# A change to a kernel

A Trainium2 kernel in raw Bass. Each change is traced through the code before it is run; then its result is given, and at the end why.

## The inputs

From the reference program:

~~~python
kernel_name = 'mk_gnn_preln_d2_gnn_r16_6123b6'
~~~

The reference program's inputs, by name, type and shape:

~~~text
x: float32 [3125, 256]
src: int32 [100000]
dst: int32 [100000]
edge_weight: float32 [100000]
L0_gnn_W1: float32 [256, 256]
L0_gnn_b1: float32 [256]
L0_gnn_g1: float32 [256]
L0_gnn_be1: float32 [256]
L0_gnn_W2: float32 [256, 256]
L0_gnn_b2: float32 [256]
L0_gnn_g2: float32 [256]
L0_gnn_be2: float32 [256]
L0_gnn_Wp: float32 [256, 256]
L0_gnn_bp: float32 [256]
L1_gnn_W1: float32 [256, 512]
L1_gnn_attn_l1: float32 [8, 64]
L1_gnn_attn_r1: float32 [8, 64]
L1_gnn_W2: float32 [512, 256]
L1_gnn_attn_l2: float32 [1, 256]
L1_gnn_attn_r2: float32 [1, 256]
~~~

## The kernel

This version passes the check below. Parts that the changes do not touch are left out, as marked.

~~~python
from contextlib import ExitStack
import concourse.bass as bass
from concourse import mybir
F32 = mybir.dt.float32
I32 = mybir.dt.int32
BF16 = mybir.dt.bfloat16
F8 = mybir.dt.float8e4
ALU = mybir.AluOpType
ACT = mybir.ActivationFunctionType
AX = mybir.AxisListType.X
P = 128
N = 3125
NB = 25
NP = NB * P
LAST = N - (NB - 1) * P
E = 100000
CH = 256
NC = 391
EP = NC * CH
# ... lines 20 to 25 stand in the diff
BIG = 1.0e30
EPS = 1e-5
class Eng:
    def __init__(self, sem):
        self.sem, self.n, self.q, self.seen = sem, 0, [], {}
    def need(self, *toks):
        for t in toks:
            if t is None:
                continue
            sem, v = t
            if self.seen.get(id(sem), 0) < v:
                self.seen[id(sem)] = v
                self.q.append(lambda e, sem=sem, v=v: e.wait_ge(sem, v))
    def do(self, f, *toks):
        self.need(*toks)
        self.n += 1
        self.q.append(lambda e: f(e).then_inc(self.sem, 1))
        return self.sem, self.n
# ... lines 44 to 49 left out
class Landing:
    def __init__(self, sem):
        self.sem, self.n = sem, 0
    def go(self, eng, f, *toks):
        eng.need(*toks)
        self.n += 16
        eng.q.append(lambda e: f(e).then_inc(self.sem, 16))
        return self.sem, self.n
def program(nc, x, src, dst, ew, w1, b1, g1, be1, w2, b2, g2, be2, wp, bp,
            gw1, al1, ar1, gw2, al2, ar2, out):
    ctx = ExitStack()
    with ctx:
        def sb(name, shape, dt=F32):
            return ctx.enter_context(nc.sbuf_tensor(name, shape, dt))
        def psum(name, shape):
            return ctx.enter_context(nc.psum_tensor(name, shape, F32))
        def sem(name):
            return ctx.enter_context(nc.semaphore(name))
        def dram(name, shape, dt=F32):
            return nc.dram_tensor(name, shape, dt).ap()
        V, T, A, G, S = (Eng(sem(f"s_{n}")) for n in "vtags")
        lands = {}
        def land(name):
            if name not in lands:
                lands[name] = Landing(sem(f"l_{name}"))
            return lands[name]
        t0 = dram("t0", [NP, D])
        t1 = dram("t1", [NP, D])
        t2 = dram("t2", [NP, 2 * D])
        t3 = dram("t3", [NP, D])
        el_d = dram("el_d", [NP, 8])
        el2_d = dram("el2_d", [NP, 1])
# ... lines 82 to 92 stand in the diff
        a0 = sb("a0", [P, 13000])
        a1 = sb("a1", [P, NB, D])
        xres = sb("xres", [P, NB, D])
# ... lines 96 to 109 stand in the diff
        wps = sb("wps", [P, 2, D])
        gw1s = sb("gw1s", [P, 2, 528])
        gw2s = sb("gw2s", [P, 4, 258])
        vec = sb("vec", [P, 7, D])
        att1 = a0[:, 6400:7424].rearrange("p (i n) -> p i n", i=2)
        att2 = a0[:, 7424:7936].rearrange("p (i n) -> p i n", i=2)
        iota = sb("iota", [P, P])
        iotab = sb("iotab", [P, P], BF16)
        ident = sb("ident", [P, P])
# ... lines 119 to 129 stand in the diff
        exb = sb("exb", [P, 8, 16])
        yt = sb("yt", [P, 2, 512])
        stat = sb("stat", [P, NB, 6])
        mv = sb("mv", [P, NB, 2])
        rstd = sb("rstd", [P, NB])
        nmr = sb("nmr", [P, NB])
        nmu = sb("nmu", [P, NB])
# ... lines 137 to 144 left out
        cin = sb("cin", [P, 2, 8])
        ps = psum("ps", [P, 8 * 512])
        pbig = [ps[:, 1024 * i:1024 * (i + 1)] for i in range(3)]
        tp = [ps[:, 512 * i:512 * (i + 1)] for i in (4, 5)]
        mp = [ps[:, 512 * i:512 * (i + 1)] for i in (6, 7)]
        def bc(ap, shape):
            return ap.to_broadcast(shape)
# ... lines 152 to 158 stand in the diff
        c_id = G.do(lambda e: e.affine_select(out=ident[:, :], in_=ident[:, :], compare_op=ALU.not_equal, fill=1.0, base=0,
                                              pattern=[[-1, P]], channel_multiplier=1), c_z)
        c_on = G.do(lambda e: e.memset(ones[:, :], 1.0))
        c_zu = G.do(lambda e: e.memset(upper[:, :], 0.0))
        c_up = G.do(lambda e: e.affine_select(out=upper[:, :], in_=upper[:, :], compare_op=ALU.is_ge, fill=1.0, base=0,
                                              pattern=[[-1, P]], channel_multiplier=1), c_zu)
        ce = G.do(lambda e: e.memset(ends[:, 0:1], -1))
# ... lines 166 to 172 stand in the diff
            for lo, p0, pn in ((0, 0, P - 1), (EFULL, P - 1, 1)):
                n = J if pn > 1 else E - EFULL
                lt = land(name).go(S, lambda e, lo=lo, p0=p0, pn=pn, n=n: e.dma_start(
                    t[p0:p0 + pn, 0:n], d[lo:lo + pn * n].rearrange("(p n) -> p n", n=n)), dep)
            return lt
# ... lines 178 to 190 stand in the diff
        for t, d in ((w1s, w1), (w2s, w2), (wps, wp)):
            d_wt = land("wt").go(S, lambda e, t=t, d=d: e.dma_start(t[:, :, :], d.rearrange("(k p) n -> p k n", p=P)))
        land("wt").go(S, lambda e: e.dma_start(gw1s[:, :, 0:512], gw1.rearrange("(k p) n -> p k n", p=P)))
        land("wt").go(S, lambda e: e.dma_start(gw2s[:, :, 0:D], gw2.rearrange("(k p) n -> p k n", p=P)))
        for i, d in enumerate((b1, g1, be1, b2, g2, be2, bp)):
            d_wt = land("wt").go(S, lambda e, i=i, d=d: e.dma_start(vec[:, i, :], d.rearrange("(o n) -> o n", o=1).to_broadcast([P, D])))
        for i, d in enumerate((al1, ar1)):
            land("att").go(S, lambda e, i=i, d=d: e.dma_start(
# ... lines 199 to 206 left out
        def scale(b, dep):
# ... lines 208 to 212 left out
            for i in range(NB + max(lag for lag, _ in stages)):
                for lag, f in sorted(stages, key=lambda st: -st[0]):
                    if 0 <= i - lag < NB:
                        f(i - lag)
        GRP = 5
        def store(t, name, b, tok):
            if b % GRP == GRP - 1:
                return land(name).go(S, lambda e: e.dma_start(
                    t[(b - GRP + 1) * P:(b + 1) * P, :].rearrange("(b p) n -> p b n", p=P), a1[:, b - GRP + 1:b + 1, :]), tok)
            return None
        K0 = {}
        def first_stats(b):
            K0[b] = scale(b, stats(b, xres[:, b, :], d_x))
        def first_norm(b):
            K0["a"] = norm(b, a1[:, b, :], xres[:, b, :], ACT.Relu, K0[b])
            store(t0, "t0", b, K0["a"])
        pipeline((0, first_stats), (2, first_norm))
        cnt = small[:, 0:NB]
        junk = a3[:, 0:J]
        c0 = V.do(lambda e: e.memset(cnt, 0.0))
        for b in range(1, NB):
# ... lines 234 to 295 stand in the diff
                k = s // P
                e.load(regs["b"], br[k:k + 1, s % P:s % P + 4])
            return e.snap(regs["b"][s % 4], min_val=0, max_val=NB - 1)
        def chunk_of(e, s):
            if s % 4 == 0:
                if "c" not in regs:
                    regs["c"] = [e.alloc_register(f"rc{i}") for i in range(4)]
# ... lines 303 to 346 stand in the diff
                t = None
# ... lines 348 to 383 stand in the diff
        dn = [0]
        tfree, yfree = [None, None], {}
        pfree = [None] * 8
        def bank(i):
            return ps[:, 512 * i:512 * (i + 1)]
        def turn(inp, K, y, slot, dep, shift=0.0):
# ... lines 390 to 397 left out
        def multiply(y, slot, K, ws, Nc, dep, pb, extra=0):
# ... lines 399 to 409 left out
        a1f = a1[:, :, :].rearrange("p b n -> p (b n)")
# ... lines 411 to 446 left out
        sti = a0[:, 10100:10100 + J].bitcast(I32)
        trb = [a0[:, o:o + 448].bitcast(BF16).rearrange("p (g e) -> p g e", e=P) for o in (10900, 12490)]
        M = {}
        jobs = []
        def job(f):
            jobs.append(f)
        def zeros():
            z = V.do(lambda e: e.memset(zer, -BIG), v_reg)
            hz = h_d.rearrange("e h -> (e h)").rearrange("(p n) -> p n", p=P)
            for i in range(4):
                land("hz").go(S, lambda e, i=i: e.dma_start(hz[:, 2 * J * i:2 * J * (i + 1)], zer), z)
            M["hz"] = land("hz").go(S, lambda e: e.dma_start(h2_d.rearrange("e h -> (e h)").rearrange("(p n) -> p n", p=P), zer[:, 0:J]), z)
            land("dp").go(S, lambda e: e.dma_start(dpn, edp_d[0:EP].rearrange("(p n) -> p n", n=J)), d_edp, v_reg)
# ... lines 460 to 469 stand in the diff
            def f():
                v = V.do(lambda e: e.tensor_tensor(ftmp[:, 0:n], g[:, k, 0:n], at[:, i, :], ALU.mult), d_wt, d_att, M.get("f"))
                M["f"] = V.do(lambda e: e.tensor_reduce(g[:, k, c:c + H], ftmp[:, 0:n].rearrange("p (h d) -> p h d", h=H), AX, ALU.add), v)
            return f
        for i in range(2):
            for k in range(2):
                job(fold(gw1s, att1, k, i, 512, 512 + 8 * i, 8))
# ... lines 477 to 479 left out
            def f():
                M["q", id(q)] = V.do(lambda e: e.tensor_tensor(q[:, :], dst_n[:, :], d, ALU.is_equal), M["dp"])
            return f
        def neg(o, q):
            def f():
                M["q", id(o)] = V.do(lambda e: e.tensor_scalar(o[:, :], q[:, :], BIG, -BIG, ALU.mult, ALU.add), M["q", id(q)])
            return f
        def least(i, q):
            def f():
                M["fl"] = V.do(lambda e: e.tensor_reduce(acol[:, i:i + 1], q[:, :], AX, ALU.min), M["q", id(q)])
            return f
        def passing():
# ... lines 492 to 496 left out
            M["pas"] = V.do(lambda e: e.memset(ct[:, 1, P:P + 1], -BIG))
        job(same(negh, dpn))
        job(same(negt, dnn))
        job(neg(negh, negh))
        job(neg(negt, negt))
        for i, q in enumerate((negh, negt)):
            job(least(i, q))
        job(passing)
        def source_bits(op, n, o):
            def f():
                v = V.do(lambda e: e.tensor_scalar(sti, src_n[:, :], n, None, op), M.get("b"), M["fl"])
                M["b"] = M["bits", n] = V.do(lambda e: e.tensor_copy(o, sti), v)
            return f
        def source_rows(o, n, w, g0, g1):
            def f():
                for g in range(g0, g1):
                    m = min(P, J - P * g)
                    t = T.do(lambda e, g=g, m=m: e.transpose(mp[1][0:m, P * (g - g0):P * (g - g0 + 1)], o[:, P * g:P * g + m], ident[:, :]),
                             M["bits", n], M.get("t"))
                for g in range(g0, g1):
                    m = min(P, J - P * g)
                    v = V.do(lambda e, g=g, m=m: e.tensor_copy(trb[w][0:m, g, :], mp[1][0:m, P * (g - g0):P * (g - g0 + 1)]), t, M.get("p"))
                M["t"] = v
# ... lines 520 to 523 left out
        def rows_out(w, d):
            def f():
                land("tr").go(S, lambda e: e.dma_start(d[0:6 * P, :].rearrange("(g j) e -> j g e", j=P), trb[w][:, 0:6, :]), M["t"])
                M["tr"] = land("tr").go(S, lambda e: e.dma_start(d[6 * P:16 * NG, :], trb[w][0:16 * NG - 6 * P, 6, :]))
            return f
        job(pad)
        for w, (op, n, o, d) in enumerate(((ALU.bitwise_and, 127, slo, trlo_d), (ALU.arith_shift_right, 7, shi, trhi_d))):
            job(source_bits(op, n, o))
# ... lines 532 to 544 stand in the diff
        v_dg = V.do(lambda e: e.tensor_copy(deg[:, :], mp[0][:, 0:NB]), hst["t"])
        pfree[6], pfree[7] = v_dg, M["t"]
        def where_edges_begin():
            T.do(lambda e: e.matmul(mp[0][:, 0:NB], ones[:, :], deg[:, :], start=True, stop=True), v_dg, pfree[6])
            t = T.do(lambda e: e.matmul(mp[1][:, 0:NB], upper[:, :], deg[:, :], start=True, stop=True), c_up, pfree[7])
            v = V.do(lambda e: e.tensor_copy(small[:, 0:NB], mp[0][:, 0:NB]), t)
            v = V.do(lambda e: e.tensor_tensor_scan(small[:, 32:32 + NB], ones[:, 0:NB], small[:, 0:NB], 0.0, ALU.mult, ALU.add), v)
            v = V.do(lambda e: e.tensor_tensor(small[:, 64:64 + NB], small[:, 32:32 + NB], small[:, 0:NB], ALU.subtract), v)
# ... lines 553 to 558 left out
        def conv_stages(tok, ws, ib, last, R, lags):
# ... lines 560 to 563 left out
            def bias(b):
# ... lines 565 to 578 left out
        d_t1 = land("t1").sem, land("t1").n
# ... lines 580 to 583 left out
        def one_hots(s):
# ... lines 585 to 590 left out
            l = land(f"ob{u}").go(S, lambda e: e.dma_start(obb[:, u, 0:16 * P], trlo_d[16 * g:16 * g + 16, :].rearrange("j e -> (j e)").rearrange(
                "(o n) -> o n", o=1).to_broadcast([P, 16 * P])), d_tr, otf["b"][u], v_ob)
            for t in range(4):
                l = land(f"ob{u}").go(S, lambda e, t=t: e.dma_start(
                    obb[25 * t:25 * t + 25, u, 16 * P:GW].rearrange("k (q e) -> k q e", e=P),
                    trhi_d[16 * g + t:16 * g + 16:4, :].rearrange("(o q) e -> o q e", o=1).to_broadcast([25, 4, P])))
            V.do(lambda e: e.tensor_scalar(obo[:, u, 0:16 * P], obb[:, u, 0:16 * P], pidx[:, :], None, ALU.is_equal, saturate=False), l, c_pi, otf["o"][u])
            v = V.do(lambda e: e.tensor_scalar(obo[:, u, 16 * P:GW], obb[:, u, 16 * P:GW], kidx[:, :], None, ALU.not_equal, saturate=False), M["k"])
# ... lines 599 to 605 stand in the diff
        A.need(*otf["o"])
        R = {}
        stage = a3[:, 0:2048].rearrange("p (u n) -> p u n", n=512)
        sfree = [None] * 4
        def turn_w(b):
            R["yw", b] = turn(a1[:, b, :], 2, ysl(2), 2, R["g", b])
        def starts(H, b, er, hd, tok):
            return land(f"sc{H}").go(G, lambda e: e.indirect_dma_start(
# ... lines 614 to 649 left out
        def carry(o, H, ways, dep):
            last = None
# ... lines 652 to 663 left out
            for w in ways:
                last = V.do(lambda e, w=w: e.tensor_copy(cin[:, w, 0:H], mp[w][:, 256:256 + H]), t1_[w])
            return last
        tbl = sb("tbl", [P, 3, 200], BF16)
        def lookup(H, elv, el_sb, groups, dep, more):
            el = el_sb.rearrange("p b h -> p h b")
            W = H * NB
# ... lines 671 to 685 left out
            cnt, t_last = [0], [None]
            def part(g, u, q, m, l):
                b = cnt[0] % 3
                cnt[0] += 1
                pp = pbig[b][:, 0:per * stride].rearrange("p (t w) -> p t w", w=stride)
# ... lines 691 to 711 left out
        def attention(H, eld, elsem, el_sb, hd, exd_flat, d, groups, look):
# ... lines 713 to 723 left out
                def f():
                    K["e", first, h] = sweep(erv, erv, negh, h, -BIG if first else cin[:, 0, h:h + 1])(*([K["l"]] if first else [K["ec"]]))
# ... lines 726 to 728 left out
            def el_sweep(h, c0, c1):
                def f():
                    ini = fv[:, c0 - 1, h:h + 1] if c0 else -BIG
                    K["f", h] = sweep(fv, elv, negh, h, ini, False, c0, c1)(K.get(("f", h)), *K.get("done", (V.n and (V.sem, V.n),)))
# ... lines 733 to 741 left out
            for c0, c1 in zip([0] + cuts[:-1], cuts):
                for h in range(H):
                    later(c1, el_sweep(h, c0, c1))
            toks, t_end = lookup(H, elv, el_sb, groups, look, more)
            while more:
                more.pop(0)[1]()
            g = None
            for j in range(16 * groups, J):
                g = land(f"eg{H}").go(G, lambda e, j=j: e.indirect_dma_start(
                    out=elv[:, j, :], out_offset=None, in_=eld,
                    in_offset=bass.IndirectOffsetOnAxis(ap=src_n[:, j:j + 1], axis=0)), elsem)
            V.need(*toks, g)
            K["done"] = (toks[0],)
            hf = J * H // 2
            halves = ((0, hf), (hf, J * H))
            le = []
            v_er = K["e", False, H - 1]
            G.need(g, *toks)
            for x, y in halves:
                g1_ = G.do(lambda e, x=x, y=y: e.tensor_tensor(flat[3][:, x:y], flat[0][:, x:y], flat[1][:, x:y], ALU.add), v_er, t_end)
                le.append(g1_)
            c0 = cuts[-1] if cuts else 0
# ... lines 764 to 783 left out
            for (x, y), p, q in zip(halves, le, lm):
                v = V.do(lambda e, x=x, y=y: e.tensor_tensor(flat[0][:, x:y], flat[0][:, x:y], flat[1][:, x:y], ALU.subtract), p, q)
                a = A.do(lambda e, x=x, y=y: e.activation(flat[2][:, x:y], flat[0][:, x:y], ACT.Exp), v)
                l = land(f"exs{H}").go(S, lambda e, x=x, y=y: e.dma_start(exd_flat[:, x:y], flat[2][:, x:y]), a)
            return l, a, (g_free,), v
        S.need(c)
        d_ex, a, v_free, v_sub = attention(8, el_d, d_el, elr[:, :, 0:8], h_d,
                            ex_d.rearrange("c p f -> (c p f)").rearrange("(p n) -> p n", p=P), R["sc"], 36, t2_land)
        acc1 = a0[:, :]
# ... lines 793 to 799 stand in the diff
        etmp = a3[:, 0:4096].rearrange("p (u n) -> p u n", n=512)
        v0 = v
        R = {}
        def elu(b):
            u = 2 * (b % 4)
            full = a13[:, b, 0:512]
            blk = full.rearrange("p (h d) -> p h d", h=8)
# ... lines 807 to 811 left out
        def elu2(b):
            u = 2 * (b % 4)
            full = a13[:, b, 0:512]
# ... lines 815 to 817 left out
        def keep2(b):
# ... lines 819 to 821 left out
            pfree[6 + b % 2], pfree[1] = a, R["c"]
            R["sc"] = starts(1, b, elr[:, b, 1:2], h2_d, R["c"])
            store(t3, "t3", b, a)
        pipeline((0, elu), (1, elu2), (2, turn2), (4, product2), (5, keep2))
        c = R["c"]
        d_t3 = land("t3").sem, land("t3").n
        d_el2 = land("el2").go(S, lambda e: e.dma_start(el2_d.rearrange("(b p) h -> p b h", p=P), elr[:, :, 0:1], allow_slow_non_contiguous=True), c)
# ... lines 829 to 840 stand in the diff
        v0 = v
        for b in range(NB):
            v = V.do(lambda e, b=b: e.scalar_tensor_tensor(out=a1[:, b, :], in0=a23[:, b, 0:D], scalar=deg[:, b:b + 1], in1=xres[:, b, :],
                                                           op0=ALU.mult, op1=ALU.add), v0)
            if b < NB - 1 and b % 6 == 5:
                land("out").go(S, lambda e, b=b: e.dma_start(out[(b - 5) * P:(b + 1) * P, :].rearrange("(b p) n -> p b n", p=P),
# ... lines 847 to 869 left out
def kernel(**inputs):
# ... lines 871 to 876 left out
    for name in _INS:
        a = _np.ascontiguousarray(inputs[name])
        arrays[f"in_{name}_dram"] = a
        args.append(nc.dram_tensor(f"in_{name}_dram", a.shape, _mybir.dt.from_np(a.dtype), kind="ExternalInput").ap())
    for i, (shape, dtype) in enumerate(_OUTS):
        dt = _mybir.dt.from_np(_np.dtype(dtype))
        args.append(nc.dram_tensor(f"out_{i}_dram", shape, dt, kind="ExternalOutput").ap())
# ... lines 884 to 887 left out
~~~

## The check

Each version is built for the chip and then run in the instruction-level simulator with its race detector on. The run must end, and the outputs must be finite and agree with the reference within bounds. A version can fail by a data race, a semaphore race, a deadlock, NaN or inf, wrong values, a read of memory that it has not written, or a refusal by the build. The simulator fills memory that was never written with NaN and refuses most reads of bytes that still belong to an earlier tile.

## Change 1, to the kernel above

~~~diff
--- before.py
+++ after.py
@@ -20,6 +20,9 @@
 J = EP // P
 EFULL = (P - 1) * J
 NS = E // CH + NB
+N1 = EP // P
+NS1 = E // P + NB
+SLOT = 264
 NG = (J + 15) // 16
 GW = 20 * P
 D = 256
@@ -82,11 +85,9 @@
         h_d = dram("h_d", [EP, 8])
         h2_d = dram("h2_d", [EP, 1])
         ex_d = dram("ex_d", [NC, P, 16])
-        ex2_d = dram("ex2_d", [NC, P, 2])
-        es_d = dram("es_d", [NC, CH], I32)
-        ed_d = dram("ed_d", [NC, CH], I32)
+        ex2_d = dram("ex2_d", [N1, P])
+        tab_d = dram("tab_d", [N1, 3 * P], I32)
         edp_d = dram("edp_d", [EP + 2], I32)
-        ewt_d = dram("ewt_d", [NC, CH])
         trlo_d = dram("trlo_d", [16 * NG, P], BF16)
         trhi_d = dram("trhi_d", [16 * NG, P], BF16)
         ot_d = dram("ot_d", [P, NG * GW], F8)
@@ -96,14 +97,16 @@
         a3 = sb("a3", [P, 6400])
         src_n = sb("src_n", [P, J], I32)
         dst_n = sb("dst_n", [P, J], I32)
-        w_n = a3[:, 1000:1000 + J]
+        last = sb("last", [1, 3 * P], I32)
         negh = sb("negh", [P, J])
         negt = sb("negt", [P, J])
-        dl = sb("dl", [P, 2, 512])
+        dl1 = sb("dl1", [P, 896])
+        wsl = sb("wsl", [P, 896])
+        src1 = sb("src1", [P, 896], I32)
         ndl = sb("ndl", [P, 2, 512])
-        wsl = sb("wsl", [P, 2, 512])
         srci = sb("srci", [P, 2, 512], I32)
         br = sb("br", [4, P], I32)
+        br1 = sb("br1", [7, P], I32)
         cr = sb("cr", [4, P], I32)
         w1s = sb("w1s", [P, 2, D])
         w2s = sb("w2s", [P, 2, D])
@@ -119,11 +122,11 @@
         ones = sb("ones", [P, P])
         upper = sb("upper", [P, P])
         ioc = sb("ioc", [P, 32])
-        sio = sb("sio", [P, 4])
+        sio = sb("sio", [P, 7])
         pidx = sb("pidx", [P, 1])
         kidx = sb("kidx", [P, 1])
         small = sb("small", [P, 512])
-        smalli = sb("smalli", [P, 64], I32)
+        smalli = sb("smalli", [P, 80], I32)
         ends = sb("ends", [1, 2], I32)
         oh = sb("oh", [P, 4, 2, P])
         oht = sb("oht", [P, 2, P])
@@ -152,7 +155,7 @@
         c_i = G.do(lambda e: e.iota(iota[:, :], [[1, P]], base=0, channel_multiplier=0, allow_small_or_imprecise_dtypes=True))
         c_ib = G.do(lambda e: e.iota(iotab[:, :], [[1, P]], base=0, channel_multiplier=0, allow_small_or_imprecise_dtypes=True))
         c_ic = G.do(lambda e: e.iota(ioc[:, :], [[1, 32]], base=0, channel_multiplier=0, allow_small_or_imprecise_dtypes=True))
-        c_s = G.do(lambda e: e.iota(sio[:, :], [[P, 4]], base=0, channel_multiplier=1, allow_small_or_imprecise_dtypes=True))
+        c_s = G.do(lambda e: e.iota(sio[:, :], [[P, 7]], base=0, channel_multiplier=1, allow_small_or_imprecise_dtypes=True))
         c_pi = G.do(lambda e: e.iota(pidx[:, :], [[1, 1]], base=0, channel_multiplier=1, allow_small_or_imprecise_dtypes=True))
         c_mh = G.do(lambda e: e.memset(mhalf[:, :], -0.5))
         c_z = G.do(lambda e: e.memset(ident[:, :], 0.0))
@@ -166,7 +169,8 @@
         ce = G.do(lambda e: e.memset(ends[:, 1:2], 5000), ce)
         m1 = V.do(lambda e: e.memset(dst_n[:, :], 4000))
         m2 = V.do(lambda e: e.memset(src_n[:, :], 0))
-        m3 = V.do(lambda e: e.memset(w_n, 0.0))
+        V.do(lambda e: e.memset(last[:, :], 0))
+        m3 = V.do(lambda e: e.memset(last[:, P:2 * P], 4000), (V.sem, V.n))
         m4 = V.do(lambda e: e.memset(xres[:, NB - 1, :], 0.0))
         def nat(t, d, name, dep):
             lt = None
@@ -178,13 +182,17 @@
         d_dst = nat(dst_n, dst, "dst", m1)
         half = 12
         d_x = land("x").go(S, lambda e: e.dma_start(xres[:, 0:half, :], x[0:half * P, :].rearrange("(b p) n -> p b n", p=P)))
+        full = E // P
+        for i, d in enumerate((src, dst, ew)):
+            o = tab_d if i < 2 else tab_d.bitcast(F32)
+            land("tab").go(S, lambda e, i=i, d=d, o=o: e.dma_start(o[0:full, P * i:P * (i + 1)], d[0:full * P].rearrange("(c k) -> c k", k=P)))
+            lo_ = last[:, P * i:P * i + E - full * P]
+            lo_ = lo_ if i < 2 else lo_.bitcast(F32)
+            d_last = land("last").go(S, lambda e, d=d, lo_=lo_: e.dma_start(lo_, d[full * P:E].rearrange("(o n) -> o n", o=1)), m3)
+        d_tab = land("tab").go(S, lambda e: e.dma_start(tab_d[full:N1, :], last[:, :]), d_last)
         d_src = nat(src_n, src, "src", m2)
-        d_w = nat(w_n, ew, "w", m3)
         land("x").go(S, lambda e: e.dma_start(xres[:, half:NB - 1, :], x[half * P:(NB - 1) * P, :].rearrange("(b p) n -> p b n", p=P)))
         d_x = land("x").go(S, lambda e: e.dma_start(xres[0:LAST, NB - 1, :], x[(NB - 1) * P:N, :]), m4)
-        d_ed = land("ed").go(S, lambda e: e.dma_start(ed_d.rearrange("c k -> (c k)").rearrange("(p n) -> p n", n=J), dst_n[:, :]), d_dst)
-        d_es = land("es").go(S, lambda e: e.dma_start(es_d.rearrange("c k -> (c k)").rearrange("(p n) -> p n", n=J), src_n[:, :]), d_src)
-        d_ew = land("ewt").go(S, lambda e: e.dma_start(ewt_d.rearrange("c k -> (c k)").rearrange("(p n) -> p n", n=J), w_n), d_w)
         land("edp").go(S, lambda e: e.dma_start(edp_d[1:EP + 1].rearrange("(p n) -> p n", n=J), dst_n[:, :]), d_dst)
         land("edp").go(S, lambda e: e.dma_start(edp_d[0:1].rearrange("(p n) -> p n", n=1), ends[:, 0:1]), ce)
         d_edp = land("edp").go(S, lambda e: e.dma_start(edp_d[EP + 1:EP + 2].rearrange("(p n) -> p n", n=1), ends[:, 1:2]), ce)
@@ -234,62 +242,59 @@
             c0 = V.do(lambda e, b=b: e.tensor_scalar(junk, dst_n[:, :], float(P * b), None, ALU.is_lt, ALU.add,
                                                      accum_out=small[:, b:b + 1]), d_dst, c0)
         eb = T.do(lambda e: e.matmul(tp[0][:, 0:NB], ones[:, :], cnt, start=True, stop=True), c0, c_on)
-        v = V.do(lambda e: e.tensor_copy(smalli[:, 0:NB], tp[0][:, 0:NB]), eb)
-        v = V.do(lambda e: e.tensor_scalar(smalli[:, 32:32 + NB], smalli[:, 0:NB], 8, None, ALU.arith_shift_right), v)
-        v = V.do(lambda e: e.tensor_copy(small[:, 32:32 + NB], smalli[:, 32:32 + NB]), v)
-        v = V.do(lambda e: e.tensor_tensor(small[:, 64:64 + NB], small[:, 32:32 + NB], ioc[:, 0:NB], ALU.add), v, c_ic)
-        cmp = small[:, 128:128 + 96].rearrange("p (k b) -> p k b", k=4)
-        v = V.do(lambda e: e.tensor_tensor(cmp, bc(sio[:, :].rearrange("p (k o) -> p k o", o=1), [P, 4, 24]),
-                                           bc(small[:, 65:65 + 24].rearrange("p (o b) -> p o b", o=1), [P, 4, 24]),
-                                           ALU.is_ge), v, c_s)
-        bs = small[:, 256:260]
-        cs = small[:, 260:264]
-        nbs = small[:, 264:268]
-        v = V.do(lambda e: e.tensor_reduce(bs, cmp, AX, ALU.add), v)
-        V.do(lambda e: e.tensor_scalar(nbs, bs, -128.0, None, ALU.mult), v)
-        v = V.do(lambda e: e.tensor_tensor(cs, sio[:, :], bs, ALU.subtract), v)
-        v = V.do(lambda e: e.tensor_scalar(cs, cs, float(NC - 1), None, ALU.min), v)
-        v_ci = V.do(lambda e: e.tensor_copy(smalli[:, 60:64], cs), v)
-        rows = {}
-        for i, (name, d, dep) in enumerate((("rs", es_d, d_es), ("rd", ed_d, d_ed), ("rw", ewt_d, d_ew))):
-            o = a0[:, 1024 * i:1024 * (i + 1)]
-            o = o.bitcast(I32) if i < 2 else o
-            for k in range(4):
-                rows[name] = land(name).go(G, lambda e, o=o, k=k, d=d: e.indirect_dma_start(
-                    out=o[:, CH * k:CH * (k + 1)], out_offset=None, in_=d,
-                    in_offset=bass.IndirectOffsetOnAxis(ap=smalli[:, 60 + k:61 + k], axis=0)), dep, v_ci)
-        rsf = a0[:, 3072:4096]
-        rdf = a0[:, 4096:5120]
-        v_rs = V.do(lambda e: e.tensor_copy(rsf, a0[:, 0:1024].bitcast(I32)), rows["rs"])
-        v_rd = None
-        for k in range(4):
-            v_rd = V.do(lambda e, k=k: e.tensor_scalar(rdf[:, CH * k:CH * (k + 1)], a0[:, 1024 + CH * k:1024 + CH * (k + 1)].bitcast(I32),
-                                                       small[:, 264 + k:265 + k], None, ALU.add), rows["rd"], v)
-        w = [None, None, None, None]
-        n = 0
+        v_cnt = V.do(lambda e: e.tensor_copy(smalli[:, 0:NB], tp[0][:, 0:NB]), eb)
+        def plan(sh, n, top, o, ci, dep):
+            v = V.do(lambda e: e.tensor_scalar(smalli[:, 32:32 + NB], smalli[:, 0:NB], sh, None, ALU.arith_shift_right), dep)
+            v = V.do(lambda e: e.tensor_copy(small[:, 32:32 + NB], smalli[:, 32:32 + NB]), v)
+            v = V.do(lambda e: e.tensor_tensor(small[:, 64:64 + NB], small[:, 32:32 + NB], ioc[:, 0:NB], ALU.add), v, c_ic)
+            cmp = small[:, 128:128 + 24 * n].rearrange("p (k b) -> p k b", k=n)
+            v = V.do(lambda e: e.tensor_tensor(cmp, bc(sio[:, 0:n].rearrange("p (k o) -> p k o", o=1), [P, n, 24]),
+                                               bc(small[:, 65:65 + 24].rearrange("p (o b) -> p o b", o=1), [P, n, 24]),
+                                               ALU.is_ge), v, c_s)
+            bs, cs, nbs = (small[:, o + 8 * i:o + 8 * i + n] for i in range(3))
+            v = V.do(lambda e: e.tensor_reduce(bs, cmp, AX, ALU.add), v)
+            V.do(lambda e: e.tensor_scalar(nbs, bs, -128.0, None, ALU.mult), v)
+            v = V.do(lambda e: e.tensor_tensor(cs, sio[:, 0:n], bs, ALU.subtract), v)
+            v = V.do(lambda e: e.tensor_scalar(cs, cs, float(top - 1), None, ALU.min), v)
+            return V.do(lambda e: e.tensor_copy(smalli[:, ci:ci + n], cs), v)
+        v_ci = plan(7, 7, N1, 304, 60, v_cnt)
+        rows = a0[:, 0:2688].bitcast(I32).rearrange("p (k w) -> p k w", k=7)
+        for k in range(7):
+            r_in = land("rows").go(G, lambda e, k=k: e.indirect_dma_start(
+                out=rows[:, k, :], out_offset=None, in_=tab_d,
+                in_offset=bass.IndirectOffsetOnAxis(ap=smalli[:, 60 + k:61 + k], axis=0)), d_tab, v_ci)
+        rsf = a0[:, 2688:3584]
+        rdf = a0[:, 3584:4480]
+        v_rs = V.do(lambda e: e.tensor_copy(rsf.rearrange("p (k w) -> p k w", k=7), rows[:, :, 0:P]), r_in)
+        for k in range(7):
+            v_rd = V.do(lambda e, k=k: e.tensor_scalar(rdf[:, P * k:P * (k + 1)], rows[:, k, P:2 * P], small[:, 320 + k:321 + k], None, ALU.add), v_ci)
         banks = tp + mp
-        tabs = []
-        for f, dep, tab in ((rsf, v_rs, srci), (rdf, v_rd, dl), (a0[:, 2048:3072], rows["rw"], wsl)):
-            for j in range(2):
-                bk = banks[n % 4]
-                for k in range(4):
-                    t = T.do(lambda e, f=f, j=j, k=k, bk=bk: e.transpose(
-                        bk[:, P * k:P * (k + 1)], f[:, CH * k + j:CH * (k + 1):2], ident[:, :]), dep, c_id, w[n % 4], v)
-                w[n % 4] = V.do(lambda e, tab=tab, j=j, bk=bk: e.tensor_copy(tab[:, j, :], bk[:, :]), t)
-                tabs.append(w[n % 4])
-                n += 1
-        v_tab = tabs[-1]
-        v_ndl = V.do(lambda e: e.tensor_scalar(ndl[:, :, :], dl[:, :, :], -1.0, None, ALU.mult), v_tab)
-        for i, (q, tab) in enumerate(((bs, br), (cs, cr))):
-            t = T.do(lambda e, q=q, i=i: e.transpose(banks[i][0:4, 0:P], q, ident[:, :]), v_tab)
-            v_reg = V.do(lambda e, i=i, tab=tab: e.tensor_copy(tab[:, :], banks[i][0:4, 0:P]), t)
+        bank_free = [None] * 4
+        used = [0]
+        rwf = a0[:, 0:2688].rearrange("p (k w) -> p k w", k=7)[:, :, 2 * P:3 * P]
+        parts = ((lambda k: rsf[:, P * k:P * (k + 1)], v_rs, src1), (lambda k: rdf[:, P * k:P * (k + 1)], v_rd, dl1),
+                 (lambda k: rwf[:, k, :], v_rd, wsl))
+        def to_slots(f, dep, tab):
+            for k0, k1 in ((0, 4), (4, 7)):
+                i = used[0] % 4
+                used[0] += 1
+                for k in range(k0, k1):
+                    t = T.do(lambda e, k=k, i=i, k0=k0: e.transpose(banks[i][:, P * (k - k0):P * (k - k0 + 1)], f(k), ident[:, :]), dep, c_id, bank_free[i], v_cnt)
+                bank_free[i] = slot_copy(tab, i, k0, k1, t)
+            return bank_free[i]
+        def slot_copy(tab, i, k0, k1, t):
+            return V.do(lambda e: e.tensor_copy(tab[:, P * k0:P * k1], banks[i][:, 0:P * (k1 - k0)]), t)
+        for f, dep, tab in parts:
+            v_tab = to_slots(f, dep, tab)
+        t = T.do(lambda e: e.transpose(banks[0][0:7, 0:P], small[:, 304:311], ident[:, :]), v_tab)
+        v_reg = V.do(lambda e: e.tensor_copy(br1[:, :], banks[0][0:7, 0:P]), t)
         NR = 6
         ring_free = [None] * 8
         oh_free = [None] * 4
         ps_free = [None] * 3
         ex_free = [None] * 8
         regs = {}
-        def block_of(e, s):
+        def block_of(e, s, br):
             if s % 4 == 0:
                 if "b" not in regs:
                     regs["b"] = [e.alloc_register(f"rb{i}") for i in range(4)]
@@ -303,44 +308,72 @@
                 k = s // P
                 e.load(regs["c"], cr[k:k + 1, s % P:s % P + 4])
             return e.snap(regs["c"][s % 4], min_val=0, max_val=NC - 1)
-        def aggregate(name, table, mode, acc, start, side=None, ahead=None):
-            F = 512 if mode == "heads" else 256
-            W = {"weights": 256, "heads": 520, "one": 257}[mode]
-            nr = NR
-            exd = {"heads": ex_d, "one": ex2_d}.get(mode)
-            ew_ = 16 if mode == "heads" else 2
+        NR1 = 24
+        ring1 = [None] * NR1
+        oh1_free = [None] * 8
+        ps1_free = [None] * 6
+        def aggregate(table, W, acc, start, side=None, ahead=None, weights=None):
+            def gather(s):
+                return land(f"g{s % NR1}").go(G, lambda e: e.indirect_dma_start(
+                    out=a3[:, SLOT * (s % NR1):SLOT * (s % NR1) + D], out_offset=None, in_=table,
+                    in_offset=bass.IndirectOffsetOnAxis(ap=src1[:, s:s + 1], axis=0)), ring1[s % NR1], ahead or start, v_tab)
+            early = [gather(s) for s in range(NR1)] if weights else []
+            ready = weights() if weights else v_tab
+            pend = []
+            done = start
+            for s in range(NS1):
+                r, so = s % NR1, s % 8
+                buf = a3[:, SLOT * r:SLOT * r + W]
+                g_in = early[s] if s < len(early) else gather(s)
+                o = oh[:, so // 2, so % 2, :]
+                ok = V.do(lambda e, s=s, o=o: e.tensor_scalar(o, iota[:, :], dl1[:, s:s + 1], wsl[:, s:s + 1], ALU.is_equal, ALU.mult),
+                          ready, c_i, oh1_free[so])
+                if len(pend) == 4:
+                    done = pend.pop(0)()
+                pp = ps[:, 512 * (s % 6):512 * (s % 6) + W]
+                t = T.do(lambda e, pp=pp, o=o, buf=buf: e.matmul(pp, o, buf, start=True, stop=True), ok, g_in, ps1_free[s % 6])
+                ring1[r] = oh1_free[so] = t
+                def evac(s=s, t=t, pp=pp):
+                    def add(e):
+                        b = block_of(e, s, br1)
+                        d = acc[:, bass.ds(b * W, W)]
+                        return e.tensor_tensor(d, d, pp, ALU.add)
+                    tok = V.do(add, t, done, v_reg)
+                    ps1_free[s % 6] = tok
+                    return tok
+                pend.append(evac)
+                if side is not None and s % 2 == 0:
+                    side(s // 2)
+            for f in pend:
+                done = f()
+            return done
+        def aggregate_heads(table, acc, start, ahead):
+            F, W = 512, 520
             pend = []
             done = start
             for s in range(NS):
-                r = s % nr
+                r = s % NR
                 buf = [a3[:, (2 * r + k) * 512:(2 * r + k) * 512 + F] for k in range(2)]
-                if exd is not None:
-                    q = s % 8
-                    x_in = land(f"ex{q}").go(S, lambda e, s=s, q=q: e.dma_start(
-                        exb[:, q, 0:ew_], exd[bass.ds(chunk_of(e, s), 1), :, :].rearrange("o p f -> (o p) f")), ex_free[q], start, v_reg)
+                q = s % 8
+                x_in = land(f"ex{q}").go(S, lambda e, s=s, q=q: e.dma_start(
+                        exb[:, q, :], ex_d[bass.ds(chunk_of(e, s), 1), :, :].rearrange("o p f -> (o p) f")), ex_free[q], start, v_slots2)
                 for k in range(2):
                     g_in = land(f"g{r}").go(G, lambda e, s=s, k=k, buf=buf: e.indirect_dma_start(
                         out=buf[k], out_offset=None, in_=table,
-                        in_offset=bass.IndirectOffsetOnAxis(ap=srci[:, k, s:s + 1], axis=0)), ring_free[r], ahead or start, v_tab)
+                        in_offset=bass.IndirectOffsetOnAxis(ap=srci[:, k, s:s + 1], axis=0)), ring_free[r], ahead or start, v_slots2)
                 so = s % 4
                 oks = []
                 for k in range(2):
                     o = oh[:, so, k, :]
-                    if mode == "heads":
-                        a = A.do(lambda e, s=s, k=k: e.activation(oht[:, k, :], iota[:, :], ACT.Abs, bias=ndl[:, k, s:s + 1]),
-                                 v_ndl, c_i, oh_free[so])
-                        ok = A.do(lambda e, k=k, o=o: e.activation(o, oht[:, k, :], ACT.Relu, bias=1.0, scale=-1.0), a)
-                    else:
-                        sc = wsl[:, k, s:s + 1] if mode == "weights" else exb[:, s % 8, k:k + 1]
-                        ok = V.do(lambda e, s=s, k=k, o=o, sc=sc: e.tensor_scalar(o, iota[:, :], dl[:, k, s:s + 1], sc, ALU.is_equal, ALU.mult),
-                                  v_tab, c_i, oh_free[so], x_in if exd is not None else None)
+                    a = A.do(lambda e, s=s, k=k: e.activation(oht[:, k, :], iota[:, :], ACT.Abs, bias=ndl[:, k, s:s + 1]),
+                             v_slots2, c_i, oh_free[so])
+                    ok = A.do(lambda e, k=k, o=o: e.activation(o, oht[:, k, :], ACT.Relu, bias=1.0, scale=-1.0), a)
                     oks.append(ok)
-                if mode == "heads":
-                    for k in range(2):
-                        bv = buf[k].rearrange("p (h d) -> p h d", h=8)
-                        mk = V.do(lambda e, k=k, bv=bv, s=s: e.tensor_tensor(
-                            bv, bv, bc(exb[:, s % 8, 8 * k:8 * k + 8].rearrange("p (h o) -> p h o", o=1), [P, 8, 64]), ALU.mult), g_in, x_in)
-                        oks.append(mk)
+                for k in range(2):
+                    bv = buf[k].rearrange("p (h d) -> p h d", h=8)
+                    mk = V.do(lambda e, k=k, bv=bv, s=s: e.tensor_tensor(
+                        bv, bv, bc(exb[:, s % 8, 8 * k:8 * k + 8].rearrange("p (h o) -> p h o", o=1), [P, 8, 64]), ALU.mult), g_in, x_in)
+                    oks.append(mk)
                 if len(pend) == 2:
                     done = pend.pop(0)()
                 pp = pbig[s % 3]
@@ -348,36 +381,22 @@
                 for k in range(2):
                     t = T.do(lambda e, pp=pp, so=so, k=k, buf=buf: e.matmul(pp[:, 0:F], oh[:, so, k, :], buf[k], start=(k == 0), stop=(k == 1)),
                              *oks, g_in, ps_free[s % 3])
-                if mode != "weights":
-                    for k in range(2):
-                        rhs = exb[:, s % 8, 8 * k:8 * k + 8] if mode == "heads" else ones[:, 0:1]
-                        off = 512 if mode == "heads" else 256
-                        t = T.do(lambda e, pp=pp, so=so, k=k, rhs=rhs, off=off: e.matmul(
-                            pp[:, 512:512 + W - off], oh[:, so, k, :], rhs, start=(k == 0), stop=(k == 1)), x_in)
+                for k in range(2):
+                    rhs, off = exb[:, s % 8, 8 * k:8 * k + 8], 512
+                    t = T.do(lambda e, pp=pp, so=so, k=k, rhs=rhs, off=off: e.matmul(
+                        pp[:, 512:512 + W - off], oh[:, so, k, :], rhs, start=(k == 0), stop=(k == 1)), x_in)
                 ring_free[r] = t
                 oh_free[so] = t
-                if exd is not None:
-                    ex_free[s % 8] = t
+                ex_free[s % 8] = t
                 def evac(s=s, t=t, pp=pp):
                     def add(e):
-                        b = block_of(e, s)
+                        b = block_of(e, s, br)
                         d = acc[:, bass.ds(b * W, W)]
-                        if mode == "one":
-                            d = acc[:, bass.ds(b * W, 256)]
-                            return e.tensor_tensor(d, d, pp[:, 0:256], ALU.add)
                         return e.tensor_tensor(d, d, pp[:, 0:W], ALU.add)
-                    tok = V.do(add, t, done, v_reg)
-                    if mode == "one":
-                        def add2(e):
-                            b = e.snap(regs["b"][s % 4], min_val=0, max_val=NB - 1)
-                            d = acc[:, bass.ds(b * W + 256, 1)]
-                            return e.tensor_tensor(d, d, pp[:, 512:513], ALU.add)
-                        tok = V.do(add2)
+                    tok = V.do(add, t, done, v_slots2)
                     ps_free[s % 3] = tok
                     return tok
                 pend.append(evac)
-                if side is not None:
-                    side(s)
             for f in pend:
                 done = f()
             return done
@@ -460,10 +479,10 @@
             M["dp"] = land("dp").go(S, lambda e: e.dma_start(dnn, edp_d[2:EP + 2].rearrange("(p n) -> p n", n=J)), d_edp, v_reg)
         job(zeros)
         def k_index():
-            v = V.do(lambda e: e.tensor_scalar(small[:, 300:303], ioc[:, 1:4], 25.0, None, ALU.mult), c_ic)
-            v = V.do(lambda e: e.tensor_tensor(small[:, 304:307], bc(pidx[:, :], [P, 3]), small[:, 300:303], ALU.is_ge), v, c_pi)
-            v = V.do(lambda e: e.tensor_reduce(small[:, 308:309], small[:, 304:307], AX, ALU.add), v)
-            M["k"] = V.do(lambda e: e.scalar_tensor_tensor(out=kidx[:, :], in0=small[:, 308:309], scalar=-25.0, in1=pidx[:, :],
+            v = V.do(lambda e: e.tensor_scalar(small[:, 480:483], ioc[:, 1:4], 25.0, None, ALU.mult), c_ic)
+            v = V.do(lambda e: e.tensor_tensor(small[:, 484:487], bc(pidx[:, :], [P, 3]), small[:, 480:483], ALU.is_ge), v, c_pi)
+            v = V.do(lambda e: e.tensor_reduce(small[:, 488:489], small[:, 484:487], AX, ALU.add), v)
+            M["k"] = V.do(lambda e: e.scalar_tensor_tensor(out=kidx[:, :], in0=small[:, 488:489], scalar=-25.0, in1=pidx[:, :],
                                                            op0=ALU.mult, op1=ALU.add), v)
         job(k_index)
         def fold(g, at, k, i, n, c, H):
@@ -532,13 +551,48 @@
             job(source_rows(o, n, w, 0, 4))
             job(source_rows(o, n, w, 4, 7))
             job(rows_out(w, d))
+        rows2 = a0[:, 6400:9472].bitcast(I32).rearrange("p (k u w) -> p k u w", k=4, u=2)
+        rf2 = a0[:, 9472:10496].rearrange("p (k w) -> p k w", k=4)
+        def plan2():
+            M["ci2"] = plan(8, 4, NC, 336, 67, v_cnt)
+            for k in range(4):
+                M["r2"] = land("rows").go(G, lambda e, k=k: e.indirect_dma_start(
+                    out=a0[:, 6400 + 768 * k:7168 + 768 * k].bitcast(I32), out_offset=None, in_=tab_d.rearrange("(c u) w -> c (u w)", u=2),
+                    in_offset=bass.IndirectOffsetOnAxis(ap=smalli[:, 67 + k:68 + k], axis=0)), M["ci2"], M["f"], M["hz"])
+        def slots2(i, tab):
+            def f():
+                if i == 0:
+                    v = V.do(lambda e: e.tensor_copy(rf2.rearrange("p k (u w) -> p k u w", u=2), rows2[:, :, :, 0:P]), M["r2"], M["b"], M["hz"])
+                else:
+                    for k in range(4):
+                        v = V.do(lambda e, k=k: e.tensor_scalar(rf2[:, k, :].rearrange("p (u w) -> p u w", u=2), rows2[:, k, :, P:2 * P],
+                                                                small[:, 352 + k:353 + k], None, ALU.add), M["s2"])
+                for j in range(2):
+                    for k in range(4):
+                        t = T.do(lambda e, k=k, j=j: e.transpose(mp[1][:, P * k:P * (k + 1)], rf2[:, k, j:CH:2], ident[:, :]), v, M["t"])
+                    if i:
+                        M["t"] = V.do(lambda e, j=j: e.tensor_scalar(tab[:, j, :], mp[1][:, :], -1.0, None, ALU.mult), t)
+                    else:
+                        M["t"] = V.do(lambda e, j=j: e.tensor_copy(tab[:, j, :], mp[1][:, :]), t)
+                M["s2"] = M["t"]
+            return f
+        def registers2():
+            for i, tab in enumerate((br, cr)):
+                t = T.do(lambda e, i=i: e.transpose(mp[1][0:4, P * i:P * (i + 1)], small[:, 336 + 8 * i:340 + 8 * i], ident[:, :]), M["t"])
+            for i, tab in enumerate((br, cr)):
+                M["t"] = V.do(lambda e, i=i, tab=tab: e.tensor_copy(tab[:, :], mp[1][0:4, P * i:P * (i + 1)]), t)
+        job(plan2)
+        job(slots2(0, srci))
+        job(slots2(1, ndl))
+        job(registers2)
         def beside(s):
             histogram(s)
             if s % 4 == 2 and jobs:
                 jobs.pop(0)()
         bits()
         d_t0 = land("t0").sem, land("t0").n
-        tok = aggregate("l0", t0, "weights", a1f, d_t0, beside)
+        tok = aggregate(t0, D, a1f, d_t0, beside)
+        v_slots2 = M["t"]
         v_xb, d_hz, v_pas, d_tr = hst["x"], M["hz"], M["pas"], M["tr"]
         S.need(d_hz)
         V.need(d_hz, d_tr)
@@ -599,7 +653,7 @@
             otf["b"][u] = v
             otf["o"][u] = land(f"oo{u}").go(S, lambda e: e.dma_start(ot_d[:, GW * g:GW * (g + 1)], obo[:, u, :]), v)
         T.need(M["f"])
-        tok = aggregate("l1", t1, "weights", a1f, d_t1, one_hots)
+        tok = aggregate(t1, D, a1f, d_t1, one_hots)
         v_sidx = M["sidx"]
         S.need(*otf["o"])
         V.need(*otf["o"])
@@ -793,7 +847,7 @@
         z = V.do(lambda e: e.memset(acc1[:, 6400:], 0.0), v_sub)
         z = V.do(lambda e: e.memset(acc1[:, 0:6400], 0.0), a)
         G.need(*t2_ready, *v_free)
-        tok = aggregate("g1", t2, "heads", acc1, d_ex, ahead=v_free[0])
+        tok = aggregate_heads(t2, acc1, d_ex, v_free[0])
         a13 = acc1.rearrange("p (b w) -> p b w", w=520)
         v = V.do(lambda e: e.tensor_scalar(den[:, :, :], a13[:, :, 512:520], 1e-30, None, ALU.max), tok)
         v = V.do(lambda e: e.reciprocal(den[:, :, :], den[:, :, :]), v)
@@ -829,12 +883,20 @@
         V.need(d_t3, c)
         G.need(c)
         d_ex2, a, v_free, v_sub = attention(1, el2_d, d_el2, elr[:, :, 0:1], h2_d,
-                             ex2_d.rearrange("c p f -> (c p f)").rearrange("(p n) -> p n", p=P), R["sc"], 45, d_t3)
+                             ex2_d.rearrange("c p -> (c p)").rearrange("(p n) -> p n", p=P), R["sc"], 45, d_t3)
         acc2 = a0[:, 0:NB * 257]
         z = V.do(lambda e: e.memset(acc2, 0.0), a)
         S.need(d_t3)
         G.need(d_t3, *v_free)
-        tok = aggregate("g2", t3, "one", acc2, d_ex2, ahead=v_free[0])
+        V.do(lambda e: e.memset(a3[:, 0:SLOT * NR1].rearrange("p (r w) -> p r w", w=SLOT)[:, :, D:D + 1], 1.0), *v_free)
+        xrow = a0[:, 8000:8896].rearrange("p (k w) -> p k w", k=7)
+        def edge_weights():
+            for k in range(7):
+                r_in = land("rows").go(G, lambda e, k=k: e.indirect_dma_start(
+                    out=xrow[:, k, :], out_offset=None, in_=ex2_d,
+                    in_offset=bass.IndirectOffsetOnAxis(ap=smalli[:, 60 + k:61 + k], axis=0)), d_ex2)
+            return to_slots(lambda k: xrow[:, k, :], r_in, wsl)
+        tok = aggregate(t3, D + 1, acc2, z, ahead=v_free[0], weights=edge_weights)
         a23 = acc2.rearrange("p (b w) -> p b w", w=257)
         v = V.do(lambda e: e.tensor_scalar(deg[:, :], a23[:, :, 256], 1e-30, None, ALU.max), tok)
         v = V.do(lambda e: e.reciprocal(deg[:, :], deg[:, :]), v)
~~~

### Trace

1. Hunks, in order.
 - Constants: N1 = 100096/128 = 782, NS1 = 781+25 = 806, SLOT = 264.
 - DRAM: `tab_d` [782, 384] replaces `es_d`, `ed_d`, `ewt_d`; `ex2_d` becomes [782, 128].
 - SBUF: `last`, `dl1`, `src1`, `br1` are new; `wsl`, `sio`, `smalli` change size; `dl`, `w_n` go.
 - Loads: the table is filled by semaphores "tab" and "last".
 - Planning: `plan`, seven "rows" gathers, `to_slots` on banks 4 to 7, `br1`.
 - `aggregate`: one chunk of 128 per slot, 24-slot ring in `a3`, PSUM banks 0 to 5. `aggregate_heads` keeps the old two-row form.
 - Jobs: `k_index` moves to `small` 480..488; `plan2`, `slots2`, `registers2` are added.
 - Calls: l0, l1, g1, and g2 with a ones column and `edge_weights`.

2. Is every word of `tab_d` written before it is read? Rows 0..780 take three column blocks from `src`, `dst`, `ew`. Row 781 takes `last`, whose first 32 words per block are the 100000-99968 = 32 leftover edges. The V memsets to 0 and then to 4000 are chained by `(V.sem, V.n)`, and the three loads wait on `m3`. `d_tab` waits for "last" at 48. The gathers wait for "tab" at 64, which all four DMAs must reach together. Closed.

3. Does the plan index correctly? For sh = 7, slot s compares s with (cnt_b>>7)+b for b = 1..24; chunk = s - bs, clamped to 781. 782 chunks and 24 boundaries make exactly 806 slots; s = 805 reaches chunk 781. For sh = 8, 391+24 = 415 = NS. `cmp` takes 128..295 of `small` for n = 7. The three results sit at 304, 312, 320 and later at 336, 344, 352, all distinct and below 480. In `smalli`, 60..66 and 67..70 fit in 80 columns.

4. `v_rd` waits only for `v_ci`, yet reads `rows[:, k, P:2 * P]`. Can it run before the gathers land? The instruction just ahead on V is `v_rs`, which waits `r_in` = 7·16 = 112. That wait stands earlier in the same V queue, so every later V instruction follows it. `rwf` is read by T after `v_rd`, hence after the landing too. The scalars at 320+k precede `v_ci`. Closed by the wait in `v_rs`.

5. `to_slots` banks: six uses take indices 0,1,2,3,0,1. The second use of index 0 waits `bank_free[0]`, a V token after its copy. `v_cnt` protects the count matmul in `tp[0]`. The copies are 512 and 384 wide, filling 896. The transpose of `small[:, 304:311]` into `banks[0][0:7, 0:P]` waits `v_tab`, which follows both copies from that bank. `block_of` reads `br1[6:7, 36:40]` at s = 804, inside [7, 128].

6. `aggregate` by hand. At s = 0 there is gather slot 0, one-hot 0, bank 0. At s = 4 the evacuation of 0 is queued before matmul 4. At s = 6 the matmul reuses bank 0 and needs evacuation 0, queued two trips earlier. At s = 24 gather slot 0 waits matmul 0. One-hot s waits matmul s-8, queued earlier. At s = 805 four remain and are drained in order. No wait points at later work. Semaphore g0 gets its next +16 only after T waited for the previous one and finished, so no two increments compete. Ring extent is 24·264 = 6336 ≤ 6400.

7. Could the first matmul in bank 4 (s = 4) collide with V reading `br1` from it? Its `ok` token lies after `v_reg` in V's count; closed. In l1 the matmuls wait gathers that wait `d_t1`, the stores of the normalised rows, so the earlier PSUM readers feeding those rows are done.

8. `plan2`: does its destination overwrite live data? `a0` 6400..9471 covers `att1`, `att2`; the gathers wait `M["f"]`, `M["hz"]` and `M["ci2"]`. `rf2` 9472..10495 overlaps `sti` 10100..10881, but `sti` is written and read by V only, its jobs run earlier, and the copy to `rf2` waits for `M["b"]`, the last read of `sti`. `trb` starts at 10900, above. G may stall on `ci2`, while V's preceding one-hots and evacuations need only gathers already issued, so there is no cycle.

9. `slots2`: V copies to `rf2`, T transposes four strided pieces into `mp[1]` after `M["t"]`, V drains. The second trip waits the first drain. The second job rewrites `rf2` after `M["s2"]`, reached only after the T reads. The -1 factor makes `ndl` as the heads bias needs. `registers2` drains both after the later transpose, and `v_slots2` is the last token. With 403 side calls, jobs pop at 2, 6, ..., 402: 101 chances, well above the printed jobs.

10. Does the call count 403 (formerly 415) starve `histogram` or `one_hots`? The body of `histogram` and the first lines of `one_hots` are left out. 391 pairs of columns, or 49 groups at eight calls, would fit; the printed lines show no failure.

11. g2: 24 early gathers wait `v_free` and `d_t3`. The V memset writes column 256 of each slot; gathers write 0..255, disjoint. T reads 257 columns after `ok`, a later V token than the memset. `start` is `z`, so additions follow the clearing of `acc2` (0..6424). `xrow` lies at 8000..8895, beyond it, and its gathers wait `d_ex2`. `to_slots` then uses indices 2 and 3 with old `bank_free` tokens: are the newer `mp` readers done? T waits `r_in`, behind `d_ex2`, behind the last exponentials, which follow the table work on V. Closed by that chain. V overwrites `wsl` after its own earlier reads.

12. `smalli` 60..66 must live until g2. No printed line rewrites them; the lines setting `M["sidx"]` are left out.

13. `oh` is shared by both aggregators with separate free lists. Heads to g2: V's evacuations waited for every heads matmul. l1 to heads: A writes `oh` after the second convolution, whose T results come after l1's matmuls; its lines are partly left out.

14. Operand legality: SBUF grows 1536+3584+3584+512+12+64-512-4096 = 4684 bytes per partition; the total cannot be formed because declarations are hidden. A 257-column fp32 output fits one 2 KiB bank, the limit the Trainium skill gives under PSUM. Gathers issue from G, as indirect DMA requires, and no G compute touches PSUM.

15. Weighing: no printed line yields a certain fault. The riskiest new access is `rows[:, k, P:2 * P]` under `v_ci`, closed by the `r_in` wait of `v_rs`; next is the reuse of `mp` in `edge_weights`, closed by `d_ex2`. The residual risk is hidden space or a hidden reader of the 415-call count. The forecast is a pass.

Verdict before the run: it passes the check (chance of passing: 80 in 100).

### Result

The version failed with a semaphore race.

~~~text
SemaphoreRace: The program ends on core 0 but no engine of the core is ordered after these semaphore increments. Wait for each on core 0 before the program ends (a plain Pool drain also waits for Pool's own DMAs):
  semaphore $109 l_src: SP (I-65) (incremented it to 16), SP (I-66) (incremented it to 32)
~~~

## Trying a fix

Both numbers of the message belong to `l_src`. `nat(src_n, src, "src", m2)` issues two loads on SP: I-65 raises the semaphore to 16, I-66 to 32, and returns that token as `d_src`. The only printed wait for it was in the `d_es` store, which the change removed with `es_d`; the table now loads `src` itself. `d_src` is left unused. `source_bits` still reads `src_n` on V, and so do G's gathers in `attention`, with no wait for `l_src` before them. A repair must wait for 32. `source_bits` alone would cover the printed V reader; `v_rs` stands earlier on V, where the removed chain through `rows["rs"]` also ended, so it likely covers any left-out reader too. `dst`, `last` and `tab` still have printed waits.

~~~diff
--- before.py
+++ after.py
@@ -266,5 +266,5 @@
         rsf = a0[:, 2688:3584]
         rdf = a0[:, 3584:4480]
-        v_rs = V.do(lambda e: e.tensor_copy(rsf.rearrange("p (k w) -> p k w", k=7), rows[:, :, 0:P]), r_in)
+        v_rs = V.do(lambda e: e.tensor_copy(rsf.rearrange("p (k w) -> p k w", k=7), rows[:, :, 0:P]), r_in, d_src)
         for k in range(7):
             v_rd = V.do(lambda e, k=k: e.tensor_scalar(rdf[:, P * k:P * (k + 1)], rows[:, k, P:2 * P], small[:, 320 + k:321 + k], None, ALU.add), v_ci)
~~~

V waits for `l_src` at 32, the total of both loads, so both increments are ordered before the end, and `src_n` has landed before `source_bits` and later work that follows V. The loads wait only for `m2` and earlier SP work, none of it behind `v_rs`, so no cycle arises. No space is added. The remaining risk is a second fault in left-out lines, such as a reader of a reused region, that this report hid. Chance of passing: 82 in 100.

The patched version passed the check.

The run confirms that a wait in `v_rs` closes the report; the patched version was not run on a chip. This cures the fault: later V work follows the loads, and G's gathers in `attention` stand on G behind those of `aggregate`, which wait for `v_tab`. It orders more than needed, since `v_rs` does not read `src_n`. `source_bits` is the nearer place. The remark on left-out readers stays a guess.

## Why change 1 failed

The check's rule here is that some engine must be ordered after each load's increments before the program ends. Before the change, `d_es` and the "rs" gathers passed that order on to V.

The Trainium skill's DMA page gives the completion semaphore as the ordering a kernel author has; the report names only the unwaited increments, not a read of `src_n`. The loads are issued long before, so bad data is unlikely in practice; not run.

The trace in hindsight. Step 1 listed the three removed DRAM copies, and no later step asked which waits went with them. Step 2 followed the new table through "tab" and "last" and stopped there; the surviving line `d_src = nat(src_n, src, "src", m2)` was never visited.

Step 8 considered `sti` only as overlapping memory and did not ask whether its source `src_n` had landed. Searching for `d_src` after the edit would have shown an assignment with no use.

Step 15's "no printed line yields a certain fault" was therefore false: two unwaited increments are certain on every schedule. The recounted numbers hold: 806 slots, 101 job chances, 4684 bytes. They had no bearing on this fault.

To carry over. When a change deletes the only instruction that waits on a load's token, search for that token's remaining uses and for every remaining reader of the loaded buffer; each reader needs an order after the load. Even where no reader is left, the check wants some engine ordered after the load's increments before the program ends, unless the load goes too.
